# A change to a kernel

A Trainium2 kernel in raw Bass for eight cores. Each change is traced through the code before it is run; then its result is given, and at the end why.

## The inputs

From the reference program:

~~~python
kernel_name = 'mk_macaron_d2_jaxref_1024_4e0655'
~~~

The reference program's inputs, by name, type and shape, before any split over the cores:

~~~text
L0_attn_x: float32 [8, 4096, 1024]
L0_attn_c_attn_w: float32 [3072, 1024]
L0_attn_c_attn_b: float32 [3072]
L0_attn_c_proj_w: float32 [1024, 1024]
L0_attn_c_proj_b: float32 [1024]
L0_ffn_W1: float32 [4096, 1024]
L0_ffn_b1: float32 [4096]
L0_ffn_W2: float32 [1024, 4096]
L0_ffn_b2: float32 [1024]
L0_ffn_scale: float32 []
L1_attn_W_in: float32 [1024, 4232]
L1_attn_conv_w: float32 [2176, 16]
L1_attn_conv_b: float32 [2176]
L1_attn_dt_bias: float32 [8]
L1_attn_A_log: float32 [8]
L1_attn_D: float32 [8]
L1_attn_init_states: float32 [8, 256, 64]
L1_attn_norm_w: float32 [2048]
L1_attn_W_out: float32 [2048, 1024]
L1_attn_W_nl: float32 [1024, 1024]
L1_attn_b_nl: float32 [1024]
L1_ffn_w_freq_real: float32 [1024, 1024]
L1_ffn_w_freq_imag: float32 [1024, 1024]
L1_ffn_bias: float32 [1024]
~~~

## The kernel

This version passes the check below. Parts that the changes do not touch are left out, as marked.

~~~python
from contextlib import ExitStack, contextmanager
import numpy as np
import ml_dtypes
import concourse.bass as bass
import concourse.mybir as mybir
from concourse.bass_utils import run_bass_kernel_spmd
F32 = mybir.dt.float32
BF16 = mybir.dt.bfloat16
AF = mybir.ActivationFunctionType
ALU = mybir.AluOpType
AX = mybir.AxisListType
BF = ml_dtypes.bfloat16
D = 1024
T = 4096
# ... lines 15 to 43 left out
def _all_parts(v):
    v = np.asarray(v, np.float32).reshape(1, -1)
    return np.ascontiguousarray(np.broadcast_to(v, (128, v.shape[1])))
# ... lines 47 to 52 left out
def host_prep(inp):
# ... lines 54 to 59 left out
    sh["scale_pp"] = np.ascontiguousarray(
        np.broadcast_to(np.asarray(inp["L0_ffn_scale"], np.float32), (128, 1)))
# ... lines 62 to 92 left out
class Sig:
    def __init__(self, g, name, *dims, step=1):
        self.sem = g.nc.alloc_semaphore(name=name)
        g.sems.append(self.sem)
        self.dims = dims
        self.step = step
        self.inc = (self.sem, step)
        self.all = (self.sem, step * int(np.prod(dims)))
    def __call__(self, *idx):
        n = 0
        for i, d in zip(idx, self.dims):
            assert 0 <= i < d
            n = n * d + i
        return (self.sem, (n + 1) * self.step)
def dma_sig(g, name, *dims):
    return Sig(g, name, *dims, step=16)
class Globals:
    def __init__(self, nc, es):
        self.nc, self.es = nc, es
        self.dr, self.sb, self.ps = {}, {}, {}
# ... lines 113 to 117 left out
    def din(self, name, shape, dt=F32):
        self.dr[name] = self.nc.dram_tensor(name, list(shape), dt, kind="ExternalInput").ap()
    def dscr(self, name, shape, dt=F32):
        self.dr[name] = self.nc.dram_tensor(name, list(shape), dt, kind="Internal").ap()
    def S(self, name, shape, dt=F32):
        self.sb[name] = self.es.enter_context(
            self.nc.sbuf_tensor("sb_" + name, list(shape), dt))
        return self.sb[name]
# ... lines 126 to 132 left out
def memory(g):
# ... lines 134 to 166 left out
    g.dscr("eo_hbm", [16, 1024], BF16)
# ... lines 168 to 174 left out
    g.S("idb", [128, 128], BF16)
# ... lines 176 to 179 left out
        g.ps[i] = g.es.enter_context(g.nc.psum_tensor(f"p{i}", [128, 512], F32))
def phase_init(g):
    nc, sb = g.nc, g.sb
    ones = Sig(g, "in_ones", 1)
    cvals = [1e-5, -0.5, 0.5, -1.0, 2.0, 1.0, 30.0, 0.0]
    for i, v in enumerate(cvals):
        nc.const_aps.register(F32, v, sb["consts"][:, i:i + 1])
    with nc.Block() as block:
        @block.gpsimd
        def _(h):
            for i, v in enumerate(cvals):
                h.memset(sb["consts"][:, i:i + 1], v)
            h.memset(sb["onesb"][:, :], 1.0)
            h.memset(sb["idb"][:, :], 1.0)
            h.memset(sb["idf"][:, :], 1.0)
            h.memset(sb["maskb"][:, :], 0.0).then_inc(*ones.inc)
            h.wait_ge(*ones(0))
            for n in ("idb", "idf"):
                h.affine_select(sb[n][:, :], sb[n][:, :], pattern=[[1, 128]],
                                compare_op=ALU.is_equal, fill=0.0, base=0, channel_multiplier=-1)
            h.affine_select(sb["maskb"][:, :], sb["maskb"][:, :], pattern=[[-1, 128]],
                            compare_op=ALU.is_ge, fill=-1e30, base=0, channel_multiplier=1)
class RowNorm:
    def __init__(self, g, tag, nt, src=None, slots=2, rs=None, tile=None, ready=None):
        self.g, self.src, self.slots = g, src, slots
        if src is not None:
# ... lines 206 to 210 left out
        self.xn = g.S(tag + "_xn", [128, 2 * 1024], BF16)
# ... lines 212 to 217 left out
        self.normed = Sig(g, tag + "_normed", nt)
        self.turned = Sig(g, tag + "_turned", nt)
        self.copied = Sig(g, tag + "_copied", nt)
# ... lines 221 to 225 left out
        return self.rs[:, q * 2:q * 2 + 1], self.rs[:, q * 2 + 1:q * 2 + 2]
    def load(self, h, t):
        if t >= self.slots:
            h.wait_ge(*self.normed(t - self.slots))
        h.dma_start(out=self.x_of(t), in_=self.src[t * 128:(t + 1) * 128, :]
                    ).then_inc(*self.loaded[t % self.slots].inc)
    def stats(self, h, t):
        q = t % 4
        st, mv = self.st[:, q * 12:q * 12 + 12], self.mv[:, q * 2:q * 2 + 2]
        h.wait_ge(*self.ready(t))
        for k in range(2):
            h.bn_stats(st[:, k * 6:k * 6 + 6],
                       self.x_of(t)[:, k * 512:k * 512 + 512]).then_inc(*self.stats_done.inc)
        h.wait_ge(*self.stats_done(t, 1))
        h.bn_aggr(mv, st).then_inc(*self.stats_done.inc)
    def root(self, h, t):
        q = t % 4
        mv = self.mv[:, q * 2:q * 2 + 2]
        rs, nm = self.rs_of(t)
        h.wait_ge(*self.stats_done(t, 2))
        h.tensor_scalar_add(mv[:, 1:2], mv[:, 1:2], 1e-5).then_inc(*self.rooted.inc)
        h.wait_ge(*self.rooted(t, 0))
        h.tensor_tensor(rs, mv[:, 1:2], self.g.sb["consts"][:, 1:2],
                        op=ALU.pow).then_inc(*self.rooted.inc)
        h.wait_ge(*self.rooted(t, 1))
        h.tensor_scalar(nm, mv[:, 0:1], -1.0, rs, op0=ALU.mult,
                        op1=ALU.mult).then_inc(*self.rooted.inc)
    def normal(self, h, t):
        s = (t % 2) * 1024
        rs, nm = self.rs_of(t)
        h.wait_ge(*self.rooted(t, 2))
        if t >= 2:
            h.wait_ge(*self.turned(t - 2))
        h.activation(out=self.xn[:, s:s + 1024], in_=self.x_of(t), func=AF.Identity,
                     scale=rs, bias=nm).then_inc(*self.normed.inc)
    def turn(self, h, t, bank, banks=2):
        s = (t % 2) * 1024
        pt = self.g.ps[bank][:, :].bitcast(BF16)
        h.wait_ge(*self.normed(t))
        if t >= banks:
            h.wait_ge(*self.copied(t - banks))
        for c in range(8):
            tr = h.transpose(pt[:, c * 128:(c + 1) * 128],
                             self.xn[:, s + c * 128:s + (c + 1) * 128], self.g.sb["idb"][:, :])
        tr.then_inc(*self.turned.inc)
    def copy_in(self, t, bank):
        return self.g.ps[bank][:, :].bitcast(BF16).rearrange("p (c w) -> p c w", c=8)
class Ffn0:
    def __init__(self, g, tag, src, dst):
        self.g, self.src, self.dst = g, src, dst
        self.w1 = g.S(tag + "_w1", [128, 8 * 4096], BF16)
        self.w2 = g.S(tag + "_w2", [128, 32 * 1024], BF16)
        self.ht = g.S(tag + "_ht", [128, 32 * 512], BF16)
        self.xlt = [g.S(tag + f"_xlt{i}", [128, 8 * 512], BF16) for i in range(2)]
        self.ln = RowNorm(g, tag + "_ln", 32, src=src)
        self.xr = g.S(tag + "_xr", [128, 2 * 1024])
        self.erow = g.S(tag + "_erow", [128, 4 * 1024], BF16)
        self.oc = g.S(tag + "_oc", [128, 64])
        self.b1 = g.S(tag + "_b1", [128, 32])
        self.sc = g.S(tag + "_scale", [128, 1])
        self.stage = [self.xr[:, 0:1024], self.xr[:, 1024:2048],
# ... lines 287 to 298 stand in the diff
        self.h_mm = Sig(g, tag + "_h_mm", 8, 32)
        self.h_act = Sig(g, tag + "_h_act", 8, 32)
        self.o_mm = Sig(g, tag + "_o_mm", 8, 4, 2)
        self.o_add = Sig(g, tag + "_o_add", 32, 2)
        self.r_in = [dma_sig(g, tag + f"_res_load{i}", 16) for i in range(2)]
        self.r_bias = Sig(g, tag + "_res_bias", 32)
        self.r_out = [dma_sig(g, tag + f"_res_store{i}", 16) for i in range(2)]
    def chunk(self, n):
        if n < 32:
            i, k = n // 8, n % 8
            return self.g.dr["w1t"][k * 128:(k + 1) * 128, i * 1024:(i + 1) * 1024]
        return self.g.dr["w2t"][(n - 32) * 128:(n - 31) * 128, :]
    def place(self, n):
        if n < 4:
# ... lines 313 to 324 stand in the diff
                h.wait_ge(*self.b2_in(0))
                h.tensor_scalar_mul(self.b2, self.b2, 0.5).then_inc(*self.b2_half.inc)
# ... lines 327 to 333 stand in the diff
        def weights(n):
            if n >= 8:
# ... lines 336 to 381 stand in the diff
        for i in range(2):
# ... lines 383 to 399 stand in the diff
                    mm = h.matmul(ps[n % 4][:, :],
                                  self.w1[:, k * 4096 + ht * 128:k * 4096 + ht * 128 + 128],
                                  xl[:, k * 512:(k + 1) * 512], start=(k == 0), stop=(k == 7))
# ... lines 403 to 408 stand in the diff
                        for half in range(2):
                            mm = h.matmul(ps[self.o_bank(0, i, half)][:, :],
                                          self.ht[:, k * 512 + i * 128:k * 512 + i * 128 + 128],
                                          self.w2[:, k * 1024 + half * 512:
                                                  k * 1024 + half * 512 + 512],
# ... lines 414 to 427 stand in the diff
                            if k >= 28:
                                h.wait_ge(*self.h_act(b, k))
                        mm = h.matmul(ps[4 + half][:, :],
                                      self.ht[:, k * 512 + i * 128:k * 512 + i * 128 + 128],
                                      self.w2[:, k * 1024 + half * 512:k * 1024 + half * 512 + 512],
# ... lines 433 to 445 stand in the diff
                h.wait_ge(*self.o_mm(b - 1, 3, 1))
            for ht in range(32):
                h.wait_ge(*self.h_mm(b, ht))
# ... lines 449 to 455 stand in the diff
        ps, ln = self.g.ps, self.ln
# ... lines 457 to 490 stand in the diff
                    self.erow[:, ip * 1024 + j:(ip + 1) * 1024:4],
                    self.oc[:, c * 8 + 4 + ip:c * 8 + 5 + ip],
# ... lines 493 to 505 stand in the diff
                        xr[:, half * 512:half * 512 + 512], ps[self.o_bank(b, i, half)][:, :], 0.5,
                        xr[:, half * 512:half * 512 + 512],
# ... lines 508 to 517 stand in the diff
            def _(h):
                self.sync(h)
            @block.gpsimd
            def _(h):
                self.gpsimd(h)
            @block.tensor
            def _(h):
                self.tensor(h)
            @block.scalar
            def _(h):
                self.scalar(h)
            @block.vector
            def _(h):
                self.vector(h)
def phase_qkv(g, kt, src):
    nc, sb, dr, ps = g.nc, g.sb, g.dr, g.ps
    wqk = g.S("qkv_wqk", [128, 8 * 2048], BF16)
    wv = g.S("qkv_wv", [128, 8 * 1024], BF16)
    wvn, wpj = kt[:, 0:8192], kt[:, 8192:16384]
    ln = RowNorm(g, "qkv_ln", 32, src=src)
    xlt = [g.S(f"qkv_xlt{i}", [128, 8 * 512], BF16) for i in range(2)]
    cs = g.S("qkv_cs", [128, 2 * 1024], BF16)
    tmp = [g.S(f"qkv_tmp{i}", [128, 512]) for i in range(8)]
    qst = [g.S(f"qkv_q{i}", [128, 8 * 512], BF16) for i in range(2)]
    vst = g.S("qkv_v", [128, 2 * 1024], BF16)
    bqk = g.S("qkv_bqk", [128, 16])
    bv = g.S("qkv_bv", [128, 8])
    bvb = g.S("qkv_bvb", [128, 8 * 128], BF16)
    small = [dma_sig(g, f"qkv_small{i}", 1) for i in range(3)]
    wload = [dma_sig(g, f"qkv_w_load{i}", 1) for i in range(3)]
    bvb_done = Sig(g, "qkv_bvb_done", 8)
    f_mm = Sig(g, "qkv_fold_mm", 8, 2)
    f_act = Sig(g, "qkv_fold_act", 8, 2)
    b_mm = Sig(g, "qkv_bias_mm", 2)
    b_add = Sig(g, "qkv_bias_add", 2)
    cs_in = [dma_sig(g, f"qkv_cs_load{i}", 16) for i in range(2)]
    qk_mm = Sig(g, "qkv_qk_mm", 8, 4, 2)
    rot = Sig(g, "qkv_rot_mul", 64, 4)
    radd = Sig(g, "qkv_rot_add", 64, 2)
    q_out = [dma_sig(g, f"qkv_q_store{i}", 4) for i in range(2)]
    v_mm = Sig(g, "qkv_v_mm", 32, 2)
    v_act = Sig(g, "qkv_v_act", 32, 2)
    v_out = [dma_sig(g, f"qkv_v_store{i}", 16) for i in range(2)]
    with nc.Block() as block:
        @block.gpsimd
        def _(h):
            h.dma_start(out=wvn.rearrange("p (k d) -> p k d", k=8),
                        in_=dr["wv"].rearrange("(k p) d -> p k d", p=128)).then_inc(*wload[0].inc)
            h.dma_start(out=wpj.rearrange("p (k d) -> p k d", k=8),
                        in_=dr["wprojt"].rearrange("(k p) d -> p k d", p=128)
                        ).then_inc(*wload[1].inc)
            h.dma_start(out=wqk[:, :].rearrange("p (k d) -> p k d", k=8),
                        in_=dr["wqkt"].rearrange("(k p) d -> p k d", p=128)
                        ).then_inc(*wload[2].inc)
            for t in range(4):
                ln.root(h, t)
            for b in range(8):
                for i in range(4):
                    for qk in range(2):
                        n = (b * 4 + i) * 2 + qk
                        t4 = [t[:, :].rearrange("p (s w) -> p s w", s=4)
# ... lines 579 to 596 left out
        def _(h):
# ... lines 598 to 605 left out
            for t in range(4):
                ln.load(h, t)
            cos_sin(0)
            cos_sin(1)
            for b in range(8):
                if b < 7:
                    ln.load(h, b * 4 + 4)
                    ln.load(h, b * 4 + 5)
                cos_sin(b * 4 + 2)
                if b < 7:
                    ln.load(h, b * 4 + 6)
                cos_sin(b * 4 + 3)
                if b < 7:
                    ln.load(h, b * 4 + 7)
# ... lines 620 to 634 left out
        def _(h):
            for t in range(4):
                ln.turn(h, t, 6 + t % 2)
# ... lines 638 to 660 left out
            for b in range(8):
                xl = xlt[b % 2]
                h.wait_ge(*ln.copied(b * 4 + 3))
                for i in range(4):
                    for qk in range(2):
# ... lines 666 to 668 left out
                        for part in range(2):
                            m = qk * 8 + i + 4 * part
                            for k in range(8):
                                mm = h.matmul(
                                    ps[qk * 2 + part][:, :],
                                    wqk[:, k * 2048 + m * 128:k * 2048 + m * 128 + 128],
                                    xl[:, k * 512:(k + 1) * 512], start=(k == 0), stop=(k == 7))
                        mm.then_inc(*qk_mm.inc)
                for i in range(4):
                    t = b * 4 + i
                    for half in range(2):
                        if t > 0:
                            h.wait_ge(*v_act(t - 1, half))
                        for k in range(8):
                            mm = h.matmul(ps[4 + half][:, :],
                                          xl[:, k * 512 + i * 128:k * 512 + i * 128 + 128],
# ... lines 685 to 687 left out
                    if b < 7:
                        ln.turn(h, t + 4, 6 + t % 2)
        @block.scalar
        def _(h):
            def copy(t):
                h.wait_ge(*ln.turned(t))
                h.activation(out=xlt[t // 4 % 2][:, :].rearrange("p (c w) -> p c w", c=8)
                             [:, :, t % 4 * 128:t % 4 * 128 + 128],
                             in_=ln.copy_in(t, 6 + t % 2),
                             func=AF.Identity).then_inc(*ln.copied.inc)
            for t in range(4):
                ln.normal(h, t)
                if t > 0:
                    copy(t - 1)
            copy(3)
            for m in range(8):
                for half in range(2):
                    n = m * 2 + half
                    h.wait_ge(*f_mm(m, half))
                    h.activation(out=wv[:, m * 1024 + half * 512:m * 1024 + half * 512 + 512],
                                 in_=ps[n % 4][:, :], func=AF.Identity).then_inc(*f_act.inc)
            for b in range(8):
                if b < 7:
                    for i in range(2):
                        ln.normal(h, b * 4 + 4 + i)
                for i in range(4):
# ... lines 714 to 716 left out
                    for half in range(2):
                        h.wait_ge(*v_mm(t, half))
                        h.activation(out=vst[:, (t % 2) * 1024 + half * 512:
                                             (t % 2) * 1024 + half * 512 + 512],
                                     in_=ps[4 + half][:, :],
                                     func=AF.Identity).then_inc(*v_act.inc)
                    if b < 7:
                        if 1 <= i <= 2:
                            ln.normal(h, b * 4 + 5 + i)
                        copy(t + 4)
        @block.vector
        def _(h):
            for t in range(4):
                ln.stats(h, t)
            h.wait_ge(*small[1](0))
            for k in range(8):
                h.tensor_scalar_mul(bvb[:, k * 128:(k + 1) * 128], sb["onesb"][:, :],
# ... lines 734 to 741 left out
            for b in range(8):
                for i in range(4):
# ... lines 744 to 759 left out
                    if b < 7:
                        ln.stats(h, b * 4 + 4 + i)
def phase_softmax(g, kt, src, dst):
    nc, sb, dr, ps = g.nc, g.sb, g.dr, g.ps
# ... lines 764 to 777 left out
    NB = len(banks)
# ... lines 779 to 805 left out
    copied = Sig(g, "sm_copied", NB)
# ... lines 807 to 812 left out
    o_add = Sig(g, "sm_o_add", NT, 2)
    with nc.Block() as block:
# ... lines 815 to 824 left out
        def _(h):
            for t in range(NT + 2):
                if t < NT:
# ... lines 828 to 833 left out
                    h.dma_start(out=x_of(t), in_=src[t * 128:(t + 1) * 128, :]
                                ).then_inc(*x_in[t % 4].inc)
                if t >= 2:
                    h.wait_ge(*o_add(t - 2, 1))
# ... lines 838 to 842 left out
        def _(h):
            def scores(u):
# ... lines 845 to 847 left out
                for j, n in enumerate(of_unit[u]):
# ... lines 849 to 860 left out
                    if diag:
                        mm = h.matmul(ps[j][:, w - 128:w], sb["idb"][:, :], sb["maskb"][:, :],
                                      start=False, stop=True)
                    mm.then_inc(*s_mm.inc)
            def turn(n):
                u, a, e = banks[n]
                j = n - of_unit[u][0]
                ptp = ps[6 + n % 2][:, :].bitcast(BF16)
                h.wait_ge(*ex(n))
                if n >= 2:
                    h.wait_ge(*copied(n - 2))
                for k in range(e - a):
                    c0 = (u % 2) * 2048 + j * 512 + k * 128
                    tr = h.transpose(ptp[:, k * 128:(k + 1) * 128], p[:, c0:c0 + 128],
                                     sb["idb"][:, :])
                tr.then_inc(*turned.inc)
            def out(n):
                u, a, e = banks[n]
                h.wait_ge(*copied(n))
                h.wait_ge(*v_in[a // 4](0))
                for half in range(2):
                    if n == of_unit[u][0] and u > 0:
                        if two(u - 1) and not second(u - 1):
                            h.wait_ge(*o_cp(units[u - 1][0] - N1, half))
                        else:
                            h.wait_ge(*o_add(units[u - 1][0], half))
# ... lines 887 to 893 left out
            for u in range(NU):
                ns = of_unit[u]
                for n in ns[:2]:
                    turn(n)
                if u + 1 < NU:
                    scores(u + 1)
                for i, n in enumerate(ns):
                    out(n)
                    if i + 2 < len(ns):
                        turn(ns[i + 2])
        @block.scalar
        def _(h):
            for u in range(NU):
# ... lines 907 to 914 left out
                if second(u):
                    h.activation(out=col(u, CR), in_=col(u - 1, UM), func=AF.Exp,
                                 bias=col(u, NM)).then_inc(*cr.inc)
                    for half in range(2):
# ... lines 919 to 921 left out
                        h.activation(out=o0[:, half * 512:half * 512 + 512], in_=ps[4 + half][:, :],
                                     func=AF.Identity).then_inc(*o_cp.inc)
        @block.vector
        def _(h):
# ... lines 926 to 940 left out
            def copy(n):
                w = (banks[n][2] - banks[n][1]) * 128
                h.wait_ge(*turned(n))
                if n >= 2:
                    h.wait_ge(*o_mm(n - 2, 1))
                h.tensor_copy(pt[:, (n % 2) * 512:(n % 2) * 512 + w],
                              ps[6 + n % 2][:, :].bitcast(BF16)[:, 0:w]).then_inc(*copied.inc)
            def finish(u):
# ... lines 949 to 954 left out
                if tq > 0:
                    h.wait_ge(*o_add(tq - 1, 1))
# ... lines 957 to 981 left out
                for half in range(2):
                    h.wait_ge(*o_mm(ns[-1], half))
                    xh = x_of(tq)[:, half * 512:half * 512 + 512]
                    h.scalar_tensor_tensor(xh, ps[4 + half][:, :], col(u, RS), xh,
                                           op0=ALU.mult, op1=ALU.add).then_inc(*o_add.inc)
            maxes(0)
            for u in range(NU):
                ns = of_unit[u]
                for n in ns[:2]:
                    copy(n)
                if u + 1 < NU:
                    maxes(u + 1)
                for n in ns[2:]:
                    copy(n)
                finish(u)
def phase_dft(g, mm_):
    nc, dr, ps = g.nc, g.dr, g.ps
# ... lines 999 to 1013 left out
    with nc.Block() as block:
# ... lines 1015 to 1081 left out
        def _(h):
            for m in range(8):
                for half in range(2):
                    h.wait_ge(*u_mm(m, half))
                    c0 = m * 1024 + half * 512
                    h.activation(out=ut[:, c0:c0 + 512], in_=ps[(m * 2 + half) % 4][:, :],
                                 func=AF.Identity).then_inc(*u_cp.inc)
            for m in range(8):
                for half in range(2):
                    h.wait_ge(*m_mm(m, half))
                    c0 = m * 1024 + half * 512
                    h.activation(out=mm_[:, c0:c0 + 512], in_=ps[4 + (m * 2 + half) % 4][:, :],
                                 func=AF.Identity).then_inc(*m_cp.inc)
def phase_spectral(g, m, src, dst, xlt, lnrs, wbc, wx):
    nc, sb, dr, ps = g.nc, g.sb, g.dr, g.ps
    NT, NS = 32, 6
    ln = RowNorm(g, "sp_ln", NT, src=src, slots=NS)
# ... lines 1099 to 1101 left out
    xl1 = [g.S(f"sp_xl{i}", [128, 1024], BF16) for i in range(2)]
# ... lines 1103 to 1109 left out
    xlv = xlt[:, :].rearrange("p (k b r m) -> p k b r m", k=8, b=4, r=8)
# ... lines 1111 to 1122 left out
    with nc.Block() as block:
        @block.sync
        def _(h):
# ... lines 1126 to 1131 left out
            for t in range(2):
                ln.load(h, t)
            h.dma_start(out=hb[:, :], in_=dr["bsp_bc"]).then_inc(*small[0].inc)
            h.dma_start(out=dtb[:, :], in_=dr["dtb_bc"]).then_inc(*small[1].inc)
            for t in range(2, 4):
                ln.load(h, t)
            for t in range(NT + 2):
# ... lines 1139 to 1142 left out
                if t + 4 < NT:
                    if t >= 2:
                        h.wait_ge(*ln2.normed(t - 2))
                        h.wait_ge(*out[(t - 2) % NS]((t - 2) // NS))
                    ln.load(h, t + 4)
# ... lines 1148 to 1161 left out
        def _(h):
            def bias(t):
                h.wait_ge(*ln.normed(t))
# ... lines 1165 to 1191 left out
        def _(h):
# ... lines 1193 to 1214 left out
            ln.turn(h, 0, 6, 1)
            for t in range(NT + 1):
                if t + 1 < NT:
                    ln.turn(h, t + 1, 6, 1)
                if t < NT:
                    h.wait_ge(*ln.copied(t))
                    for half in range(2):
                        if t > 0:
                            h.wait_ge(*add(t - 1, half))
                        for k in range(8):
                            mm = h.matmul(ps[half][:, :], xl1[t % 2][:, k * 128:(k + 1) * 128],
# ... lines 1226 to 1228 left out
                if t > 0:
                    ln2.turn(h, t - 1, 7, 1)
                if t >= 8:
                    if t % 8 == 0:
                        h.wait_ge(*ln2.copied(t - 1))
# ... lines 1234 to 1237 left out
        def _(h):
            def copy(t):
                h.wait_ge(*ln.turned(t))
                if t >= 2:
                    h.wait_ge(*mm_(t - 2, 1))
                h.activation(out=xl1[t % 2][:, :], in_=ps[6][:, :].bitcast(BF16),
                             func=AF.Identity).then_inc(*ln.copied.inc)
# ... lines 1245 to 1253 left out
            ln.normal(h, 0)
            copy(0)
            ln.normal(h, 1)
            for t in range(NT):
                if t + 1 < NT:
                    copy(t + 1)
                if t + 2 < NT:
                    ln.normal(h, t + 2)
                if t >= 8:
                    silu(t - 8)
                ln2.normal(h, t)
# ... lines 1265 to 1267 left out
        def _(h):
            def copy2(t):
                b, i = t // 8, t % 8
                h.wait_ge(*ln2.turned(t))
                h.tensor_copy(xlv[:, :, b, :, i * 16:i * 16 + 16],
                              ln2.copy_in(t, 7).rearrange("p k (m r) -> p k r m", r=8)
                              ).then_inc(*ln2.copied.inc)
# ... lines 1275 to 1280 left out
            for t in range(3):
                ln.stats(h, t)
            for t in range(NT + 1):
                if t < NT:
# ... lines 1285 to 1290 left out
                    ln2.stats(h, t)
                if t > 0:
                    copy2(t - 1)
                if t + 3 < NT:
                    ln.stats(h, t + 3)
# ... lines 1296 to 1299 left out
def phase_conv(g, xlt, wbc, wx, dtraw):
    nc, sb, dr, ps = g.nc, g.sb, g.dr, g.ps
# ... lines 1302 to 1313 left out
    xlv = xlt[:, :].rearrange("p (k b r m) -> p k b r m", k=8, b=4, r=8)
# ... lines 1315 to 1336 left out
    with nc.Block() as block:
# ... lines 1338 to 1374 left out
        def _(h):
# ... lines 1376 to 1387 left out
            def turn(u, k):
                i, b = units[u]
                n = t_no[u, k]
                pt = ps[2 + n % 2][:, :].bitcast(BF16)
                if k == 0:
                    h.wait_ge(*in_cp(u, 7))
                if n >= 2:
                    h.wait_ge(*tr_cp(n - 2))
                for j in range(8):
                    c0 = (k * 8 + j) * 128
                    tr = h.transpose(pt[:, j * 128:(j + 1) * 128], xp[u % 2][:, c0:c0 + 128],
                                     sb["idb"][:, :])
                tr.then_inc(*tr_mm.inc)
# ... lines 1401 to 1418 left out
            def rest(u, r):
                nt, nq = wide(units[u][0]) // 128, wide(units[u][0]) // 64
                if r < nt:
                    turn(u, r)
# ... lines 1423 to 1432 left out
        def _(h):
# ... lines 1434 to 1447 left out
            def copy(u, r):
                i, b = units[u]
                w = wide(i)
                if r == 0 and u >= 2:
                    h.wait_ge(*tr_mm(t_no[u - 2, w_last(u - 2)]))
                h.wait_ge(*in_mm(u, r))
                h.activation(out=xp[u % 2][:, 0:8 * w].rearrange("p (g r c) -> p g r c", r=8, c=16)
                             [:, :, r, :],
                             in_=ps[(u * 8 + r) % 2][:, 0:w].rearrange("p (g c) -> p g c", c=16),
                             func=AF.Identity).then_inc(*in_cp.inc)
            def w_last(u):
                return wide(units[u][0]) // 128 - 1
            for u in range(NU + 1):
                nq = wide(units[u - 1][0]) // 64
                for r in range(8):
                    if u < NU:
                        copy(u, r)
# ... lines 1465 to 1471 left out
        def _(h):
            def build(i, k):
# ... lines 1474 to 1477 left out
                h.tensor_tensor(bv.rearrange("p (n r c) -> p n r c", r=8, c=16),
                                wk[:, gr * 24:(gr + 8) * 24].rearrange("p (n r) -> p n r", r=8)
                                .unsqueeze(3).broadcast_to([128, 24, 8, 16]),
                                delta[:, :].unsqueeze(1).unsqueeze(1).broadcast_to([128, 24, 8, 16]),
# ... lines 1482 to 1493 left out
            def bias(u, q):
# ... lines 1495 to 1500 left out
                h.tensor_tensor(tmp[n % 2][:, :].rearrange("p (g r c) -> p g r c", g=4, r=8),
                                ps[4 + n % 3][:, :].rearrange("p (g r c) -> p g r c", g=4, r=8),
                                cb[:, c0:c0 + 64].rearrange("p (g c) -> p g c", g=4).unsqueeze(2)
                                .broadcast_to([128, 4, 8, 16]), op=ALU.add).then_inc(*c_b.inc)
            h.reduce_sum(delta[:, :], sb["idf"][:, :].rearrange("p (r c) -> p c r", r=8),
# ... lines 1506 to 1511 left out
            for u, (i, b) in enumerate(units):
# ... lines 1513 to 1521 left out
                elif 0 < i < 4:
                    build(i + 1, b)
def phase_ssd(g, src, dst, lnrs, dtraw):
    nc, sb, dr, ps = g.nc, g.sb, g.dr, g.ps
    NC, NI, NX = 32, 38, 5
# ... lines 1527 to 1561 left out
    xr = g.S("sd_x", [128, NX * 1024])
    bnl = g.S("sd_bnl", [128, 1024])
    hb = g.S("sd_hb", [128, 1024])
    xl = g.S("sd_xl", [128, 2 * 1024], BF16)
# ... lines 1566 to 1571 left out
    def x_of(k):
        return xr[:, (k % NX) * 1024:(k % NX) * 1024 + 1024]
# ... lines 1574 to 1616 left out
    ln = RowNorm(g, "sd_ln", NC, tile=x_of, ready=lambda t: x_add(t, 1))
# ... lines 1618 to 1634 left out
    before = {u: freed[uses[i - 2][0]](*uses[i - 2][1:]) for i, u in enumerate(uses) if i >= 2}
    emptied = {"xt": lambda k, i: ln.copied(k), "gt": gt_cp, "tt": lambda k, i: tt_cp(k)}
    round_before = {u: emptied[rounds[i - 1][0]](*rounds[i - 1][1:])
                    for i, u in enumerate(rounds) if i >= 1}
    with nc.Block() as block:
        @block.sync
        def _(h):
# ... lines 1642 to 1660 left out
            for n in range(NI):
# ... lines 1662 to 1679 left out
                if 0 <= n - 2 < NC:
# ... lines 1681 to 1685 left out
                    h.dma_start(out=x_of(k), in_=src[k * 128:(k + 1) * 128, :]
# ... lines 1687 to 1694 left out
        def _(h):
            def make_m(n):
# ... lines 1697 to 1700 left out
                h.tensor_tensor(heads(mg), heads(ee),
                                gm[:, :].unsqueeze(1).broadcast_to([128, 8, 128]),
# ... lines 1703 to 1737 left out
            h.tensor_tensor(heads(idd), sb["idf"][:, :].unsqueeze(1).broadcast_to([128, 8, 128]),
                            dd.unsqueeze(2).broadcast_to([128, 8, 128]),
# ... lines 1740 to 1746 left out
            for n in range(NI):
# ... lines 1748 to 1754 left out
                if 0 <= k < NC:
                    h.wait_ge(*ln.normed(k))
# ... lines 1757 to 1787 left out
                if n < NC:
# ... lines 1789 to 1793 left out
                    h.tensor_tensor(rt[:, n:n + 1], q, sb["consts"][:, 1:2],
                                    op=ALU.pow).then_inc(*root.inc)
        @block.tensor
        def _(h):
# ... lines 1798 to 1805 left out
            def turn_bc(n):
# ... lines 1807 to 1811 left out
                h.transpose(pt[0:64, 256:384], xs[:, x0:x0 + 64], sb["idb"][:, :])
                h.transpose(pt[:, 384:512], xs[:, x0 + 64:x0 + 192], sb["idb"][:, :])
                h.transpose(pt[0:32, 512:640], parts[:, n * 64:n * 64 + 32], sb["idb"][:, :])
                h.transpose(pt[0:32, 640:768], parts[:, n * 64 + 32:n * 64 + 64],
                            sb["idb"][:, :]).then_inc(*bc_mm.inc)
# ... lines 1817 to 1828 left out
            def exponent(n):
                h.wait_ge(*el_done(n, 1))
                for k in range(2):
# ... lines 1832 to 1838 left out
                    mm = h.matmul(p[:, :], sb["idb"][:, :], neg[:, :], start=False, stop=True)
# ... lines 1840 to 1867 left out
            def turn_g(n, k):
                pt = turn_round(("gt", n, k))
                h.wait_ge(*gate(n, 3))
                for c in range(8):
                    c0 = (n % 2) * 2048 + (k * 8 + c) * 128
                    tr = h.transpose(pt[:, c * 128:(c + 1) * 128], gy[:, c0:c0 + 128],
                                     sb["idb"][:, :])
# ... lines 1875 to 1887 left out
            def turn_t(n):
                pt = turn_round(("tt", n, 0))
                h.wait_ge(*t_done(n, 1))
                for c in range(8):
                    c0 = (n % 2) * 1024 + c * 128
                    tr = h.transpose(pt[:, c * 128:(c + 1) * 128], tk[:, c0:c0 + 128],
                                     sb["idb"][:, :])
# ... lines 1895 to 1906 left out
            def spectral(n, half):
                p = bank(("f", n, half))
                h.wait_ge(*ln.copied(n))
                if n == 0:
                    h.wait_ge(*wm_in(0))
                for c in range(8):
                    c0 = (n % 2) * 1024 + c * 128
                    mm = h.matmul(p[:, :], xl[:, c0:c0 + 128],
# ... lines 1915 to 1929 left out
            for n in range(NI):
# ... lines 1931 to 1937 left out
                if xt:
                    turn_round(("xt", n - 5, 0))
                    ln.turn(h, n - 5, 2, 1)
# ... lines 1941 to 1972 left out
        def _(h):
# ... lines 1974 to 1987 left out
            def state(n, q):
# ... lines 1989 to 1991 left out
                h.activation(out=st[:, q * 512:(q + 1) * 512], in_=hs[:, q * 512:(q + 1) * 512],
                             func=AF.Identity).then_inc(*s_hi.inc)
            def turned(n, k):
# ... lines 1995 to 1998 left out
                h.activation(out=gt[:, c0:c0 + 1024], in_=ps[2][:, :].bitcast(BF16),
                             func=AF.Identity).then_inc(*gt_cp.inc)
# ... lines 2001 to 2031 left out
            for n in range(NI):
                if n + 1 < NC:
                    exp_l(n + 1)
                if 0 <= n - 5 < NC:
# ... lines 2036 to 2039 left out
                    h.activation(out=xl[:, (k % 2) * 1024:(k % 2) * 1024 + 1024],
                                 in_=ps[2][:, :].bitcast(BF16),
                                 func=AF.Identity).then_inc(*ln.copied.inc)
# ... lines 2043 to 2064 left out
                if 0 <= n - 4 < NC:
                    ln.normal(h, n - 4)
                if n < 2:
                    for w in range(n * 8, n * 8 + 8):
                        h.wait_ge(*wo_in[w % NX](w // NX))
                        h.activation(out=wo[:, w * 1024:(w + 1) * 1024], in_=x_of(w),
                                     func=AF.Identity, scale=nw[:, w:w + 1]).then_inc(*wo_fold.inc)
        @block.vector
        def _(h):
# ... lines 2074 to 2083 left out
            def make_ce(n):
# ... lines 2085 to 2088 left out
                h.tensor_tensor(heads(ce, n % 2), heads(el),
                                ctd[:, :].unsqueeze(1).broadcast_to([128, 8, 128]),
                                op=ALU.mult).then_inc(*ce_done.inc)
            def make_bw(n):
# ... lines 2093 to 2096 left out
                for k in range(2):
                    i = h.tensor_tensor(heads(bw, n % 2)[:, :, k * 64:(k + 1) * 64],
                                        xs[:, b0:b0 + 64].unsqueeze(1).broadcast_to([128, 8, 64]),
                                        wv[:, n * 8:n * 8 + 8].unsqueeze(2).broadcast_to([128, 8, 64]),
# ... lines 2101 to 2142 left out
            def residual(k, half):
                h.wait_ge(*x_pre(k))
                h.wait_ge(*n_mm(k, half))
                xh = x_of(k)[:, half * 512:half * 512 + 512]
                h.scalar_tensor_tensor(xh, ps[bank_of["nl", k, half]][:, :],
                                       lnrs[:, 2 * k + 1:2 * k + 2], xh, op0=ALU.add,
                                       op1=ALU.add).then_inc(*x_add.inc)
# ... lines 2150 to 2173 left out
            h.scalar_tensor_tensor(scr[3].rearrange("p (c h) -> p c h", h=8),
                                   scr[2].rearrange("p (c h) -> p c h", h=8), -1.0,
                                   ea.unsqueeze(1).broadcast_to([128, 32, 8]), op0=ALU.mult,
# ... lines 2177 to 2193 left out
            for n in range(NI):
# ... lines 2195 to 2224 left out
                if nl:
                    residual(n - 3, 0)
                    residual(n - 3, 1)
                    ln.stats(h, n - 3)
def build_program():
    nc = bass.Bass("TRN2", target_bir_lowering=False, dynamic_dma_scratch_size=16384)
    with ExitStack() as es:
# ... lines 2232 to 2239 left out
        with g.room():
            kt = g.S("kt", [128, 8 * T], BF16)
            g.S("attn_b", [128, 1024])
            g.attn_b = g.sb["attn_b"]
# ... lines 2244 to 2252 left out
        with g.room():
            lnrs = g.S("mamba_rs", [128, 64])
            dtraw = g.S("mamba_dt", [128, 256])
            with g.room():
                xlt = g.S("mamba_xlt", [128, 8 * T], BF16)
                wbc = g.S("mamba_wbc", [128, 8 * 128], BF16)
                wx = [g.S(f"mamba_wx{i}", [128, 8 * 512], BF16) for i in range(2)]
                with g.room():
# ... lines 2261 to 2264 left out
                    phase_spectral(g, m, xa, xb, xlt, lnrs, wbc, wx)
                    g.retire()
                with g.room():
                    phase_conv(g, xlt, wbc, wx, dtraw)
# ... lines 2269 to 2283 left out
~~~

## The check

Each version is built for the chip and then run in the instruction-level simulator with its race detector on. The run must end, and the outputs must be finite and agree with the reference within bounds. A version can fail by a data race, a semaphore race, a deadlock, NaN or inf, wrong values, a read of memory that it has not written, or a refusal by the build. The simulator fills memory that was never written with NaN and refuses most reads of bytes that still belong to an earlier tile.

## Change 1, to the kernel above

~~~diff
--- before.py
+++ after.py
@@ -287,12 +287,18 @@
                       self.xlt[1][:, 0:2048].bitcast(F32), self.xlt[1][:, 2048:4096].bitcast(F32)]
         self.early = [self.ht[:, (4 + i) * 2048:(5 + i) * 2048].bitcast(F32) for i in range(4)]
         self.b2 = self.erow[:, 0:2048].bitcast(F32)
+        self.sel = self.w2[:, 27 * 1024:27 * 1024 + 512]
+        self.xl1 = self.w2[:, 28 * 1024:32 * 1024]
         self.small = [dma_sig(g, tag + f"_small{i}", 1) for i in range(2)]
         self.staged = [dma_sig(g, tag + f"_staged{i}", 15) for i in range(4)]
         self.staged_early = [dma_sig(g, tag + f"_staged_early{i}", 1) for i in range(4)]
         self.folded = Sig(g, tag + "_folded", 64)
         self.eo_out = dma_sig(g, tag + "_eo_store", 1)
-        self.e_in = [dma_sig(g, tag + f"_even_load{i}", 1) for i in range(2)]
+        self.e_in = dma_sig(g, tag + "_even_load", 1)
+        self.sel_made = Sig(g, tag + "_sel", 1)
+        self.e_mm = Sig(g, tag + "_even_mm", 8)
+        self.e_cp = [Sig(g, tag + f"_even_copy{i}", 4) for i in range(2)]
+        self.xl1_in = dma_sig(g, tag + "_block1_move", 1)
         self.oc_done = Sig(g, tag + "_odd_cols", 1)
         self.b2_in = dma_sig(g, tag + "_b2_load", 1)
         self.b2_half = Sig(g, tag + "_b2_half", 1)
@@ -313,12 +319,26 @@
             return self.early[n], self.staged_early[n], 0
         return self.stage[n % 4], self.staged[n % 4], n // 4 - 1
     def o_bank(self, b, i, half):
-        return (4 + i * 2 + half) % 8 if b == 0 else 4 + half
+        return i * 2 + half if b == 0 else 4 + half
+    def xl_of(self, b):
+        return self.xlt[0] if b == 0 else self.xlt[(b + 1) % 2]
+    def even_copy(self, h, i, half):
+        n = i * 2 + half
+        h.wait_ge(*self.e_mm(n))
+        to = self.erow[:, i * 1024 + half * 512:i * 1024 + half * 512 + 512]
+        if half == 0:
+            h.activation(out=to, in_=self.g.ps[n % 6][:, :],
+                         func=AF.Identity).then_inc(*self.e_cp[0].inc)
+        else:
+            h.tensor_copy(to, self.g.ps[n % 6][:, :]).then_inc(*self.e_cp[1].inc)
     def gpsimd(self, h):
-        for t in range(4):
+        h.tensor_copy(self.sel.rearrange("p (v w) -> p v w", v=4),
+                      self.g.sb["idb"][:, 1:9:2].unsqueeze(2).broadcast_to([128, 4, 128])
+                      ).then_inc(*self.sel_made.inc)
+        for t in range(8):
             self.ln.root(h, t)
         for b in range(8):
-            if b < 7:
+            if 0 < b < 7:
                 for i in range(4):
                     self.ln.root(h, b * 4 + 4 + i)
             if b == 0:
@@ -327,7 +347,10 @@
                 h.wait_ge(*self.b2_half(0))
             for t in range(b * 4, b * 4 + 4):
                 xr = self.xr[:, (t % 2) * 1024:(t % 2) * 1024 + 1024]
-                h.wait_ge(*self.r_in[t % 2](t // 2))
+                if b == 0:
+                    h.wait_ge(*self.o_add(t, 1))
+                else:
+                    h.wait_ge(*self.r_in[t % 2](t // 2))
                 h.tensor_tensor(xr, xr, self.b2, op=ALU.add).then_inc(*self.r_bias.inc)
     def sync(self, h):
         dr, ln = self.g.dr, self.ln
@@ -336,46 +359,57 @@
                 h.wait_ge(*self.folded(n - 4))
             to, sig, _ = self.place(n)
             h.dma_start(out=to, in_=self.chunk(n)).then_inc(*sig.inc)
-        def evens(i):
-            h.dma_start(out=self.erow[:, :].rearrange("p (v d) -> p v d", v=4),
-                        in_=dr["eo_hbm"][8 * i:8 * i + 8:2, :].partition_broadcast(128)
-                        ).then_inc(*self.e_in[i].inc)
+        def residual(t):
+            if t >= 2:
+                h.wait_ge(*self.r_out[t % 2](t // 2 - 1))
+            h.dma_start(out=self.xr[:, (t % 2) * 1024:(t % 2) * 1024 + 1024],
+                        in_=self.src[t * 128:(t + 1) * 128, :]).then_inc(*self.r_in[t % 2].inc)
         ln.load(h, 0)
         ln.load(h, 1)
         h.dma_start(out=self.b1[:, :], in_=dr["b1_pp"]).then_inc(*self.small[0].inc)
         h.dma_start(out=self.sc[:, :], in_=dr["scale_pp"]).then_inc(*self.small[1].inc)
-        for n in range(8):
+        for n in range(6):
             weights(n)
-        h.wait_ge(*ln.normed(0))
-        h.dma_start(out=dr["eo_hbm"], in_=ln.xn[1:17, 0:1024]).then_inc(*self.eo_out.inc)
-        h.wait_ge(*self.eo_out(0))
-        evens(0)
         ln.load(h, 2)
         ln.load(h, 3)
-        for n in range(8, 64):
+        h.dma_start(out=dr["eo_hbm"], in_=ln.xn[1:17, 0:1024]).then_inc(*self.eo_out.inc)
+        for n in range(6, 64):
             weights(n)
+            if n in (10, 12, 22, 24):
+                ln.load(h, 4 + (10, 12, 22, 24).index(n))
             if n == 35:
-                evens(1)
+                h.wait_ge(*self.eo_out(0))
+                h.dma_start(out=self.erow[:, :].rearrange("p (v d) -> p v d", v=4),
+                            in_=dr["eo_hbm"][8:16:2, :].partition_broadcast(128)
+                            ).then_inc(*self.e_in.inc)
+            if n == 41:
+                h.wait_ge(*self.h_mm(0, 31))
+                for t in range(4, 8):
+                    h.wait_ge(*ln.copied(t))
+                h.dma_start(out=self.xlt[0][:, :], in_=self.xl1).then_inc(*self.xl1_in.inc)
+        h.wait_ge(*self.folded(60))
+        residual(0)
+        h.wait_ge(*self.folded(61))
+        residual(1)
         h.wait_ge(*self.folded(63))
         h.dma_start(out=self.b2, in_=dr["b2_bc"]).then_inc(*self.b2_in.inc)
         for b in range(8):
-            if b < 7:
+            if 0 < b < 7:
                 for i in range(2):
                     ln.load(h, b * 4 + 4 + i)
             for k in range(5):
                 t = b * 4 + k
-                if k < 4:
-                    if t >= 2:
-                        h.wait_ge(*self.r_out[t % 2](t // 2 - 1))
-                    h.dma_start(out=self.xr[:, (t % 2) * 1024:(t % 2) * 1024 + 1024],
-                                in_=self.src[t * 128:(t + 1) * 128, :]
-                                ).then_inc(*self.r_in[t % 2].inc)
-                if k == 1 and b < 7:
+                if k < 4 and t >= 2:
+                    residual(t)
+                if k == 1 and 0 < b < 7:
                     ln.load(h, b * 4 + 6)
                     ln.load(h, b * 4 + 7)
                 if k > 0:
                     t -= 1
-                    h.wait_ge(*self.o_add(t, 1))
+                    if b == 0:
+                        h.wait_ge(*self.r_bias(t))
+                    else:
+                        h.wait_ge(*self.o_add(t, 1))
                     h.dma_start(out=self.dst[t * 128:(t + 1) * 128, :],
                                 in_=self.xr[:, (t % 2) * 1024:(t % 2) * 1024 + 1024]
                                 ).then_inc(*self.r_out[t % 2].inc)
@@ -383,17 +417,35 @@
             h.wait_ge(*self.r_out[i].all)
     def tensor(self, h):
         ps, ln = self.g.ps, self.ln
-        for t in range(4):
+        ln.turn(h, 0, 6)
+        h.wait_ge(*self.sel_made(0))
+        for i in range(4):
+            for half in range(2):
+                n = i * 2 + half
+                if n >= 6:
+                    h.wait_ge(*self.e_cp[half](0))
+                h.matmul(ps[n % 6][:, :], self.sel[:, i * 128:(i + 1) * 128],
+                         ln.xn[:, half * 512:half * 512 + 512],
+                         start=True, stop=True).then_inc(*self.e_mm.inc)
+        for t in range(1, 4):
             ln.turn(h, t, 6 + t % 2)
         for b in range(8):
-            xl = self.xlt[b % 2]
-            h.wait_ge(*ln.copied(b * 4 + 3))
+            xl = self.xl_of(b)
+            if b == 1:
+                h.wait_ge(*self.xl1_in(0))
+            else:
+                h.wait_ge(*ln.copied(b * 4 + 3))
             for ht in range(32):
                 n = b * 32 + ht
                 if n >= 4:
                     h.wait_ge(*self.h_act((n - 4) // 32, (n - 4) % 32))
+                if b == 0 and ht < 2:
+                    h.wait_ge(*self.e_cp[ht](3))
+                if b == 0 and ht in (12, 16, 24, 28):
+                    t = 4 + (12, 16, 24, 28).index(ht)
+                    ln.turn(h, t, 6 + t % 2)
                 if b == 1 and ht < 4:
-                    h.wait_ge(*self.o_add(2 + ht // 2, ht % 2))
+                    h.wait_ge(*self.o_add(ht // 2, ht % 2))
                 for k in range(8):
                     if b == 0 and ht % 8 == 0:
                         h.wait_ge(*self.folded(ht + k))
@@ -403,6 +455,7 @@
                 mm.then_inc(*self.h_mm.inc)
             if b == 0:
                 h.wait_ge(*self.h_act(0, 31))
+                h.wait_ge(*ln.copied(7))
                 for k in range(32):
                     h.wait_ge(*self.folded(32 + k))
                     for i in range(4):
@@ -414,14 +467,12 @@
                                           start=(k == 0), stop=(k == 31))
                             if k == 31:
                                 mm.then_inc(*self.o_mm.inc)
-                for i in range(4):
-                    if i == 0:
-                        h.wait_ge(*self.o_add(1, 1))
-                    ln.turn(h, 4 + i, 6 + i % 2)
                 continue
             for i in range(4):
                 for half in range(2):
-                    if b * 4 + i > 4:
+                    if b * 4 + i == 4:
+                        h.wait_ge(*self.o_add(2, half))
+                    else:
                         h.wait_ge(*self.o_add(b * 4 + i - 1, half))
                     for k in range(32):
                         if i + half == 0:
@@ -433,13 +484,19 @@
                                       start=(k == 0), stop=(k == 31))
                     mm.then_inc(*self.o_mm.inc)
                 if b < 7:
+                    if b == 1 and i == 0:
+                        h.wait_ge(*self.o_add(3, 1))
                     ln.turn(h, b * 4 + 4 + i, 6 + i % 2)
     def scalar(self, h):
         ps, ln = self.g.ps, self.ln
-        for t in range(4):
-            if t == 2:
-                h.wait_ge(*self.eo_out(0))
-            ln.normal(h, t)
+        ln.normal(h, 0)
+        ln.normal(h, 1)
+        for i in range(4):
+            self.even_copy(h, i, 0)
+        h.wait_ge(*self.e_mm(7))
+        h.wait_ge(*self.eo_out(0))
+        ln.normal(h, 2)
+        ln.normal(h, 3)
         h.wait_ge(*self.small[0](0))
         for b in range(8):
             if b > 0:
@@ -449,7 +506,9 @@
                 h.activation(out=self.ht[:, ht * 512:(ht + 1) * 512],
                              in_=ps[(b * 32 + ht) % 4][:, :], func=AF.Gelu,
                              bias=self.b1[:, ht:ht + 1]).then_inc(*self.h_act.inc)
-            if b < 7:
+                if b == 0 and ht in (9, 13, 21, 25):
+                    ln.normal(h, 4 + (9, 13, 21, 25).index(ht))
+            if 0 < b < 7:
                 for i in range(4):
                     ln.normal(h, b * 4 + 4 + i)
     def vector(self, h):
@@ -457,34 +516,48 @@
         def copy(t):
             b, i = t // 4, t % 4
             h.wait_ge(*ln.turned(t))
-            h.tensor_copy(self.xlt[b % 2][:, :].rearrange("p (c w) -> p c w", c=8)
-                          [:, :, i * 128:(i + 1) * 128],
+            xl = self.xl1 if b == 1 else self.xl_of(b)[:, :]
+            h.tensor_copy(xl.rearrange("p (c w) -> p c w", c=8)[:, :, i * 128:(i + 1) * 128],
                           ln.copy_in(t, 6 + t % 2)).then_inc(*ln.copied.inc)
-        for t in range(4):
-            ln.stats(h, t)
+        ln.stats(h, 0)
+        ln.stats(h, 1)
         copy(0)
         h.wait_ge(*self.small[1](0))
         h.wait_ge(*ln.copied(0))
         h.tensor_scalar_mul(self.oc[:, :].rearrange("p (c v) -> p c v", c=8),
                             self.xlt[0][:, :].rearrange("p (c w) -> p c w", c=8)[:, :, 2:18:2],
                             self.sc[:, 0:1]).then_inc(*self.oc_done.inc)
-        for t in range(1, 4):
-            copy(t)
+        for i in range(4):
+            self.even_copy(h, i, 1)
+        copy(1)
+        ln.stats(h, 2)
+        ln.stats(h, 3)
         h.wait_ge(*self.oc_done(0))
-        h.wait_ge(*self.e_in[0](0))
+        h.wait_ge(*self.e_cp[0](3))
+        h.wait_ge(*self.e_cp[1](3))
         for n in range(32):
             i, k = n // 8, n % 8
+            if n in (1, 2):
+                copy(n + 1)
+            if n in (14, 16, 26, 28):
+                ln.stats(h, 4 + (14, 16, 26, 28).index(n))
+            if n in (20, 22):
+                copy(n // 2 - 6)
             at, sig, c = self.place(n)
             h.wait_ge(*sig(c))
             h.scalar_tensor_tensor(
                 self.w1[:, k * 4096 + i * 1024:k * 4096 + i * 1024 + 1024],
                 self.erow[:, i * 1024:(i + 1) * 1024], self.oc[:, k * 8 + i:k * 8 + i + 1],
                 at, op0=ALU.mult, op1=ALU.add).then_inc(*self.folded.inc)
-        h.wait_ge(*self.e_in[1](0))
+        h.wait_ge(*self.e_in(0))
         for n in range(32):
             j, c = n // 8, n % 8
             at, sig, k = self.place(32 + n)
             h.wait_ge(*sig(k))
+            if n == 28:
+                h.wait_ge(*self.xl1_in(0))
+            if n in (0, 2):
+                copy(6 + n // 2)
             for ip in range(4):
                 f = h.scalar_tensor_tensor(
                     self.w2[:, n * 1024 + ip * 256:n * 1024 + ip * 256 + 256],
@@ -493,13 +566,16 @@
                     at[:, ip * 256:ip * 256 + 256], op0=ALU.mult, op1=ALU.add)
             f.then_inc(*self.folded.inc)
         for b in range(8):
-            if b < 7:
+            if 0 < b < 7:
                 for i in range(4):
                     ln.stats(h, b * 4 + 4 + i)
             for i in range(4):
                 t = b * 4 + i
                 xr = self.xr[:, (t % 2) * 1024:(t % 2) * 1024 + 1024]
-                h.wait_ge(*self.r_bias(t))
+                if b == 0:
+                    h.wait_ge(*self.r_in[t % 2](t // 2))
+                else:
+                    h.wait_ge(*self.r_bias(t))
                 for half in range(2):
                     h.wait_ge(*self.o_mm(b, i, half))
                     h.scalar_tensor_tensor(
@@ -508,10 +584,6 @@
                         op0=ALU.mult, op1=ALU.add).then_inc(*self.o_add.inc)
                 if 0 < b < 7:
                     copy(t + 4)
-                elif b == 0 and i > 0:
-                    copy(t + 3)
-            if b == 0:
-                copy(7)
     def run(self):
         with self.g.nc.Block() as block:
             @block.sync
~~~

### Trace

1. The diff, hunk by hunk.
- Init: `sel` is `w2` columns 27648..28159 and `xl1` is `w2` columns 28672..32767. `e_in` becomes one Sig; `sel_made`, `e_mm`, `e_cp[2]` and `xl1_in` are new.
- `o_bank` for b=0 becomes `i*2+half` (banks 0..7). `xl_of` and `even_copy` are new.
- gpsimd: builds `sel`, roots tiles 0..7 up front, and in block 0 adds b2 after `o_add`.
- sync: the first even broadcast and the explicit `normed(0)` wait go; loads 4..7 sit among the weights; `xl1` moves to `xlt[0]` at n=41; residuals 0 and 1 come early.
- tensor: eight selector matmuls, turns 4..7 inside block 0, new bank waits in block 1.
- scalar and vector: even copies, with norms, stats and copies interleaved.

2. Values of the selector. `idb[:, 1:9:2]` is columns 1,3,5,7 broadcast to 128, so `sel[p, v*128+w]` is 1 only at p=1+2v. The product puts row 1+2v of `xn` on every partition. The old broadcast took `eo_hbm` rows 0,2,4,6, that is `xn` rows 1,3,5,7. They are the same rows. Each bf16 value times one, plus zeros, survives fp32 and the cast back. Operands are [128,128] and [128,512] bf16 in SBUF, with output in one full 2 KiB bank. gpsimd touches only SBUF, and `idb` comes from the init block.

3. Is `xn` slot 0 ready and held? `ln.turn(h, 0, 6)` waits `normed(0)` before the selector matmuls. For the `eo_hbm` store, the removed `normed(0)` wait returns inside `load(2)`: t=2 ≥ slots=2 gives `wait_ge(normed(0))`, and `load(2)` precedes the store. Tile 2 overwrites slot 0 only after scalar's `e_mm(7)`, `eo_out(0)` and `turned(0)`. All three readers are covered.

4. Selector banks. n=0..5 use banks 0..5; n=6 uses bank 0 after `e_cp[0](0)` (the n=0 copy), n=7 uses bank 1 after `e_cp[1](0)` (n=1). Block 0's ht=0 and ht=1 wait `e_cp[0](3)` and `e_cp[1](3)`, the last even copies of each engine, so banks 0..5 are all emptied. Turns use 6 and 7. Folds read `erow` after both `e_cp` waits, vector's own included.

5. Could the start deadlock? sync sends weights 0..5 without waits, then needs `normed(0)` and `normed(1)`. Vector does stats 0 and 1, copy 0, oc, even copies, copy 1, then stats 2 and 3. copy 1 needs `turned(1)`, after e_mm 7, which needs only the two first even copies. Scalar then norms tile 2, whose load was sent before the eo store. Vector folds 0 and then does copy(2), needing `normed(2)`; nothing there needs fold 1. Sync's weights(8) waits `folded(4)`, after copy(3). The start drains.

6. Interleaved tiles 4..7.
- Tile 4: load after weights(10) (folded 6), stats at fold 14, norm after act 9 (folded through 15), turn before ht=12, copy at fold 20 (`20//2-6=4`).
- Tile 5: load after weights(12), stats at 16, norm after act 13, turn at ht=16 placed above the `folded(16+k)` loop, copy at 22.
- Tile 6: load after weights(22) needs `normed(4)`; stats at 26. Norm follows act 21, turn at ht=24 is before `folded(24+)`, copy at second-loop n=0.
- Tile 7: load after weights(24) needs `normed(5)`; stats at 28, norm after act 25 (folded 31), turn at ht=28, copy at n=2.
Each need lies behind the point that waits. Slots of rs and mv are t%4: stats(4) follows load(4), hence `normed(2)`, hence `normed(0)`. `copied(t-2)` guards each turn: turn 6 waits copy 4 and turn 7 waits copy 5.

7. `w2` aliasing. `sel` is overwritten at fold 59; vector has waited `e_mm(7)` by then. `xl1` is written by vector copies 4..7 (last at folded 34). sync's move waits `copied` 4..7 and `h_mm(0,31)`, the last reader of `xlt[0]`; those matmuls need only folds through 31. Vector waits `xl1_in(0)` before second-loop n=28, the first fold into `xl1`. Sync holds at n=41 without blocking: copy 7 came earlier, and acts and norms need nothing later from sync. Block 1's matmuls wait `xl1_in(0)`.

8. Which `xlt` does each block use? `xl_of`: 0→0, 1→0, 2→1, 3→0. `xlt[1]` staging is finished before copies 8..11, which follow fold 63 on vector. Copy 12 into `xlt[0]` waits `turned(12)`, behind block 1's matmuls, and the Trainium skill's TensorE page says matmuls complete in program order.

9. `erow` and staging. The second even load waits `folded(31)` through weights(35), and `eo_out(0)`. b2 comes after `folded(63)`. Residual 0 overwrites stage[0], last used by n=60, after `folded(60)`; residual 1 overwrites stage[1], n=61, after `folded(61)`. Each staging DMA semaphore has one transfer in flight, since n waits for fold n-4.

10. Block 0 output banks. Banks 0..3: `h_act(0,31)`. Banks 4 and 5: step 4. Banks 6 and 7: `copied(7)`. In block 1, ht=0..3 wait `o_add(ht//2, ht%2)`, exactly the owners of banks 0..3. Output t=4 waits `o_add(2, half)` for bank 4+half. Turn 8 follows `o_add(3,1)`, which frees 6 and 7. No bank is left unguarded.

11. Reversed residual order. Block 0: vector waits `r_in[t%2](t//2)`, adds; gpsimd waits `o_add(t,1)`, adds halved b2; sync waits `r_bias(t)` and stores. Sync k=1 stores 0, k=2 loads residual 2 after `r_out[0](0)` and stores 1, k=3 loads 3 and stores 2, k=4 stores 3. Block 1 starts with residual 4 after `r_out[0](1)`, then gpsimd waits `r_in[0](2)`=48; the count matches loads 0,2,4. Only the order of the additions changes the sum.

12. Block 1 restart. Loads 8 and 9 need `normed(6)` and `normed(7)`; loads 10 and 11 need `normed(8)` and `normed(9)`, which scalar makes after block 1's acts. Those acts depend on block 0's `o_mm` and `o_add`, all earlier. gpsimd roots 8..11 at b=1, so no tile is rooted twice or missed. The last trip, b=7, skips loads, roots and turns alike.

13. Forecast: no fault was found. The riskiest access is the `xl1` borrow inside `w2`, closed by `h.wait_ge(*self.xl1_in(0))` before second-loop n=28 together with sync's `copied` waits. Remaining doubt lies in the unseen lines and the long interleaving; a pass is expected.

Verdict before the run: it passes the check (chance of passing: 90 in 100).

### Result

The version passed the check. It also gave the right result on a Trainium2 chip.

## Why change 1 passed

A near version deadlocked:

~~~text
DeadlockException: Deadlock detected!
simulate(): machine quiescent with 5 timeline(s) still parked — deadlock:
  Core 0: DVE waits for PE, PE waits for DVE.
  Core 0: DVE is stuck at I-6228 (EventSemaphore, just before kernel.py:519): f0a_ln_turned (Sem105) is 4 and must be >= 5. PE I-863 (Matmult, kernel.py:268) would add 1, but comes 39 instructions after I-824, where PE is stuck; 27 more instructions would add to it.
  Core 0: PE is stuck at I-824 (EventSemaphore, just before kernel.py:451): f0a_folded (Sem117) is 15 and must be >= 16. DVE I-6231 (TensorScalarPtr, kernel.py:547) would add 1, but comes 3 instructions after I-6228, where DVE is stuck; 48 more instructions would add to it.
[cut]
~~~

From that version to this one:

~~~diff
--- before.py
+++ after.py
@@ -376,6 +376,6 @@
         for n in range(6, 64):
             weights(n)
-            if n in (12, 16, 20, 24):
-                ln.load(h, 1 + n // 4)
+            if n in (10, 12, 22, 24):
+                ln.load(h, 4 + (10, 12, 22, 24).index(n))
             if n == 35:
                 h.wait_ge(*self.eo_out(0))
@@ -442,6 +442,7 @@
                 if b == 0 and ht < 2:
                     h.wait_ge(*self.e_cp[ht](3))
-                if b == 0 and ht >= 12 and ht % 4 == 0 and ht < 28:
-                    ln.turn(h, 1 + ht // 4, 6 + (1 + ht // 4) % 2)
+                if b == 0 and ht in (12, 16, 24, 28):
+                    t = 4 + (12, 16, 24, 28).index(ht)
+                    ln.turn(h, t, 6 + t % 2)
                 if b == 1 and ht < 4:
                     h.wait_ge(*self.o_add(ht // 2, ht % 2))
@@ -506,6 +507,6 @@
                              in_=ps[(b * 32 + ht) % 4][:, :], func=AF.Gelu,
                              bias=self.b1[:, ht:ht + 1]).then_inc(*self.h_act.inc)
-                if b == 0 and ht >= 9 and ht % 4 == 1 and ht < 25:
-                    ln.normal(h, 2 + ht // 4)
+                if b == 0 and ht in (9, 13, 21, 25):
+                    ln.normal(h, 4 + (9, 13, 21, 25).index(ht))
             if 0 < b < 7:
                 for i in range(4):
@@ -539,8 +540,8 @@
             if n in (1, 2):
                 copy(n + 1)
-            if n in (12, 16, 20, 24):
-                ln.stats(h, 1 + n // 4)
-            if n in (15, 19, 23, 27):
-                copy((n + 1) // 4)
+            if n in (14, 16, 26, 28):
+                ln.stats(h, 4 + (14, 16, 26, 28).index(n))
+            if n in (20, 22):
+                copy(n // 2 - 6)
             at, sig, c = self.place(n)
             h.wait_ge(*sig(c))
@@ -556,4 +557,6 @@
             if n == 28:
                 h.wait_ge(*self.xl1_in(0))
+            if n in (0, 2):
+                copy(6 + n // 2)
             for ip in range(4):
                 f = h.scalar_tensor_tensor(
~~~

The schedule could most easily break in the first fold loop, where vector both makes the folds and copies turned tiles (4 to 7 in the near version; here only 4 and 5 of these, with 6 and 7 moved to the second loop). PE issues in program order and waits `self.folded(ht + k)` for all eight k at ht 0, 8, 16 and 24. A copy is therefore safe only before a fold that PE does not need to reach that tile's turn.

The near version ran `copy((n + 1) // 4)` at n=15, so copy(4) came before fold 15. Turn 4 stood at ht=12, behind ht=8, whose k=7 trip waits `folded(15)`. The message shows this: DVE at I-6228 has `f0a_ln_turned` at 4 and needs 5, while PE at I-824 has `f0a_folded` at 15 and needs 16. Each engine's missing increment lies behind its own wait.

Here `if n in (20, 22):` puts copy(4) before fold 20, and fold 15 is already issued. Turn 5 at ht=16 stands above that group's fold waits, so copy(5) at 22 is safe too. By the code, the near version's copy(6) at n=23 with turn 6 at ht=20 would likely have formed a second cycle through `folded(23)` (not run). This version moves copy(6) past fold 31, to n=0 of the second loop, and turns tile 6 at ht=24, above that group's waits, so PE needs folds only through 23 to reach the turn.

The rule comes from the code's waits and is confirmed by the message.

The trace in hindsight. Step 6 decided it. It set load, stats, norm, turn and copy of tiles 4 to 7 against fold numbers: turn 4 at ht=12 needs folds through 15, and copy(4) comes at fold 20. That rules out the very cycle in the near run.

Step 13 ranked the `xl1` borrow as riskiest; the neighbouring run failed in the interleaving, which the same step kept as remaining doubt. The pass settles that doubt for this schedule.

Recounted values that hold: `sel` overwritten at fold 59, `r_in[0](2)`=48, and `o_add(2, half)` for banks 4 and 5.

Step 6's "Slots of rs and mv are t%4" rests partly on left-out lines: q is printed for mv, but not inside `rs_of`.

To carry over. When work on later tiles is interleaved into a loop whose outputs another in-order engine awaits in groups, compare each inserted wait's loop index with the highest index that engine needs before it reaches the awaited instruction.
